# A change to a kernel

A Trainium2 kernel in raw Bass. Each change is traced through the code before it is run; then its result is given, and at the end why.

## The inputs

From the reference program:

~~~python
kernel_name = 'mk_adaln_ffn_d2_seqx_r4_22ac69'
~~~

The reference program's inputs, by name, type and shape:

~~~text
x: float32 [8, 256, 512]
cond_2048: float32 [8, 512]
L0_cond_W_emb: float32 [512, 1024]
L0_cond_b_emb: float32 [1024]
L0_cond_g_norm: float32 [512]
L0_cond_W_qkv: float32 [512, 1536]
L0_cond_g_q: float32 [32]
L0_cond_g_k: float32 [32]
L0_cond_W_out: float32 [512, 512]
L0_ffn_w_up_q: int32 [2048, 512]
L0_ffn_w_up_scale: float32 [2048, 8]
L0_ffn_b_up: float32 [2048]
L0_ffn_w_up_lora_a: float32 [512, 16]
L0_ffn_w_up_lora_b: float32 [16, 2048]
L0_ffn_w_down_q: int32 [512, 2048]
L0_ffn_w_down_scale: float32 [512, 32]
L0_ffn_b_down: float32 [512]
L0_ffn_w_down_lora_a: float32 [2048, 16]
L0_ffn_w_down_lora_b: float32 [16, 512]
L1_cond_coupling: float32 [512, 512]
L1_cond_bias: float32 [512]
L1_ffn_Wr: float32 [512, 8]
L1_ffn_Wg: float32 [8, 512, 352]
L1_ffn_Wu: float32 [8, 512, 352]
L1_ffn_Wd: float32 [8, 352, 512]
L1_ffn_Sg: float32 [512, 1408]
L1_ffn_Su: float32 [512, 1408]
L1_ffn_Sd: float32 [1408, 512]
L1_ffn_Wsg: float32 [512, 1]
~~~

## The kernel

This version passes the check below. Parts that the changes do not touch are left out, as marked.

~~~python
import concourse.bass as bass
from concourse import mybir
from contextlib import ExitStack
F32, F16, BF16, I32 = mybir.dt.float32, mybir.dt.float16, mybir.dt.bfloat16, mybir.dt.int32
ALU = mybir.AluOpType
ACT = mybir.ActivationFunctionType
AX = mybir.AxisListType
P = 128
E1, F1, FS = 8, 352, 1408
LANES = P // E1
TE = F1 // LANES
TS = FS // P
TILES = TE + TS
Q_BITS = 8
B, T, N = 8, 256, 512
NC = N // P
HEADS, DH = 16, 32
HPC = P // DH
# ... lines 19 to 24 left out
DT, EPSILON, ALPHA, BETA, CLAMP = 0.01, 0.08, 0.7, 0.8, 20.0
def layer0(nc, dram, xs, wk, w_split):
    ctx = ExitStack()
    with ctx:
        sb = lambda n, s, d=F32: ctx.enter_context(nc.sbuf_tensor(n, s, d))
# ... lines 30 to 43 left out
        work = sb("work", [P, 5 * NC * T])
        sq = work[:, 0:1024].rearrange("p (c t) -> p c t", c=NC)
# ... lines 46 to 64 left out
        late = sb("late", [P, 3 * NC * T])
# ... lines 66 to 71 left out
        bank = [ctx.enter_context(nc.psum_tensor(f"l0bank{i}", [P, 512], F32)) for i in range(8)]
        G, Rb, Ob, D = bank[0:2], bank[2:4], bank[4:6], bank[6:8]
        names = ("x_in xs_in emb_in qkv_in codes0 codes1 lora vec_in eye mm_ss mm_lora a_sqx a_rstd a_sq a_hr a_v a_exp a_up "
                 "p_nrm p_qk p_hr p_v p_s p_t p_pv p_ot p_wo p_up p_dn d_xn d_qk d_max d_pt d_o d_ot d_x1 d_x2 chain achain amps gch wo_in stage scaled half_in0 half_in1 half_out0 half_out1 half_read half_split gmax seq plseq plmul summed").split()
        S = {n: sem("l0_" + n) for n in names}
        block = ctx.enter_context(nc.Block())
        xv = xs[:, 0:NC * B * T].rearrange("p (c b t) -> p c b t", c=NC, b=B)
# ... lines 79 to 91 left out
        def _(sp):
# ... lines 93 to 98 left out
            for h in range(PIECES):
# ... lines 100 to 102 left out
                if h < PIECES // 2:
                    cols = slice(h % 2 * PIECE, h % 2 * PIECE + PIECE)
                    sp.dma_start(codes[u], dram["up_q"][:, h // 2, cols]).then_inc(codes_in[u], 16)
# ... lines 106 to 108 left out
                else:
                    hc = 2 * (h - PIECES // 2)
                    sp.dma_start(codes[u], dram["dn_q"][:, hc:hc + 2, :].rearrange("p a n -> p (a n)")).then_inc(codes_in[u], 16)
# ... lines 112 to 115 left out
                if h == 3:
                    sp.dma_start(w_out[:], dram["w_out"]).then_inc(S["wo_in"], 16)
            def load_half(tile, a, reads):
                sp.wait_ge(S["half_read"], reads)
                sp.sem_inc(S["seq"], 1)
                sp.dma_start(half_in[a][:], dram["w_tiles"][bass.ds(tile, 1), :, a * N:(a + 1) * N].rearrange("o p n -> (o p) n")).then_inc(half_loaded[a], 16)
# ... lines 122 to 124 left out
            with sp.Fori(0, TILES) as tile:
                for a in range(2):
                    load_half(tile, a, 2 * TILES + 2 * tile + a + 1)
                for a in range(2):
                    sp.wait_ge(S["half_split"], 2 * tile + a + 1)
                    sp.sem_inc(S["seq"], 1)
                    sp.dma_start(w_split[bass.ds(tile, 1), :, a * 2 * N:(a + 1) * 2 * N].rearrange("o p n -> (o p) n"),
                                 half_out[a][:].rearrange("p h n -> p (h n)")).then_inc(half_stored[a], 16)
            for a in range(2):
                sp.wait_ge(half_stored[a], 16 * TILES + 16)
        @block.gpsimd
        def _(pl):
            pl.sem_inc(S["half_read"], 2)
            for a in range(2):
                pl.sem_inc(half_stored[a], 16)
# ... lines 140 to 154 left out
            with pl.Fori(0, TILES) as tile:
                for a in range(2):
# ... lines 157 to 159 left out
                    pl.sem_inc(S["plseq"], 1)
                    pl.tensor_scalar(size, half_in[a][:], 0.0, 2.0, ALU.max, ALU.mult).then_inc(S["plmul"], 1)
                    pl.wait_ge(S["plmul"], n + 1)
                    pl.tensor_tensor(size, size, half_in[a][:], ALU.subtract).then_inc(S["half_read"], 1)
                    pl.wait_ge(S["half_read"], n + 3)
                    pl.tensor_tensor(bound, bound, size, ALU.add).then_inc(S["summed"], 1)
            pl.wait_ge(S["summed"], 2 * TILES + 1)
# ... lines 167 to 185 left out
            with pl.Fori(0, TILES) as tile:
                for a in range(2):
                    pl.wait_ge(half_loaded[a], 16 * (TILES + tile) + 16)
                    pl.wait_ge(half_stored[a], 16 * tile + 16)
                    pl.sem_inc(S["plseq"], 1)
                    pl.tensor_scalar(half_out[a][:, 0, :], half_in[a][:], wk[:, 0:1], None, ALU.mult)
                    pl.tensor_scalar(half_in[a][:], half_in[a][:], wk[:, 0:1], None, ALU.mult).then_inc(S["plmul"], 1)
                    pl.wait_ge(S["plmul"], 2 * TILES + 2 * tile + a + 1)
                    pl.tensor_tensor(half_out[a][:, 1, :], half_in[a][:], half_out[a][:, 0, :], ALU.subtract).then_inc(S["half_split"], 1)
                    pl.wait_ge(S["half_split"], 2 * tile + a + 1)
                    pl.sem_inc(S["half_read"], 1)
        @block.scalar
        def _(act):
            act.dma_start(xv[:, :, 0, :], dram["x"][:, :, 0, :]).then_inc(S["x_in"], 16)
            act.dma_start(w_qkv[:], dram["w_qkv"]).then_inc(S["qkv_in"], 16)
            act.dma_start(xv[:, :, 1:, :], dram["x"][:, :, 1:, :]).then_inc(S["xs_in"], 16)
# ... lines 202 to 210 left out
            def batch(b, ffn):
                act.activation(sq[:], xv[:, :, bass.ds(b, 1), :].rearrange("p c o t -> p c (o t)"), ACT.Square).then_inc(S["a_sqx"], 1)
                act.wait_ge(S["p_nrm"], b + 1)
                act.activation(rs[:, 0, :], Rb[0][:, 0:T], ACT.Ln, scale=1.0 / N, bias=eps).then_inc(S["achain"], 1)
                act.wait_ge(S["achain"], b * 5 + 1)
                act.activation(rs[:, 1, :], rs[:, 0, :], ACT.Exp, scale=-0.5).then_inc(S["a_rstd"], 1)
                def square(c):
                    act.wait_ge(S["p_qk"], b * NC + c + 1)
                    act.activation(sqh[:, c % 2], G[c % 2][:].rearrange("p (a t) -> p a t", a=2), ACT.Square).then_inc(S["a_sq"], 1)
                square(0)
                for c in range(NC):
# ... lines 222 to 224 left out
                    act.activation(rh[:, c % 2], Rb[c % 2][:].rearrange("p (a t) -> p a t", a=2), ACT.Ln, scale=1.0 / DH, bias=eps).then_inc(S["achain"], 1)
                    act.wait_ge(S["achain"], b * 5 + 2 + c)
                    act.activation(rh[:, c % 2], rh[:, c % 2], ACT.Exp, scale=-0.5).then_inc(S["a_hr"], 1)
                for i in range(2):
                    act.wait_ge(S["p_v"], b * 2 + i + 1)
                    act.activation(v[:, i, :], Ob[i][:], ACT.Copy).then_inc(S["a_v"], 1)
# ... lines 231 to 233 left out
                for h in range(HEADS):
# ... lines 235 to 239 left out
                    for qc in range(2):
                        ins = act.activation(pr[:, h % 2, qc, :], G[h % 2][:, qc * T:(qc + 1) * T], ACT.Exp,
                                             bias=nmax[:, h % 2, qc:qc + 1], accum_out=psum_e[:, h, qc:qc + 1])
# ... lines 243 to 250 left out
        def _(pe):
            mm = nc.tensor.matmul
# ... lines 253 to 292 left out
            def batch(b, ffn):
# ... lines 294 to 304 left out
                def head_norm(c):
# ... lines 306 to 308 left out
                    mm(Rb[c % 2][:], headones[:], sqh[:, c % 2].rearrange("p a t -> p (a t)"), start=True, stop=True).then_inc(S["p_hr"], 1)
# ... lines 310 to 390 left out
        def _(dve):
            count = [0]
            def link(ins, at=None):
                count[0] += 1
                ins.then_inc(S["chain"], 1)
                dve.wait_ge(S["chain"], count[0] if at is None else at + count[0])
# ... lines 397 to 403 left out
            base = count[0]
            KD = 2
            def restore(h):
# ... lines 407 to 409 left out
                dve.scalar_tensor_tensor(scales[u], codes[u], 7.5, scales[u], ALU.subtract, ALU.mult).then_inc(S["scaled"], 1)
# ... lines 411 to 419 left out
            def second(n, i):
                dve.wait_ge(S["p_dn"], n * 2 + i + 1)
                for c in (2 * i, 2 * i + 1):
                    slot = xv[:, c, bass.ds(n, 1), :].rearrange("p o t -> p (o t)")
                    ins = dve.scalar_tensor_tensor(slot, D[i][:, (c % 2) * T:(c % 2 + 1) * T], bias2[:, c:c + 1], slot, ALU.add, ALU.add)
                ins.then_inc(S["d_x2"], 1)
            def batch(b, ffn):
                count[0] = 0
                at = base + b * KD
# ... lines 429 to 434 left out
                for c in range(NC):
                    dve.wait_ge(S["a_hr"], b * NC + c + 1)
                    dve.scalar_tensor_tensor(qk[:, c, 0, :], G[c % 2][:, 0:T], g_q, rh[:, c % 2, 0, :], ALU.mult, ALU.mult)
                    dve.tensor_tensor(qk[:, c, 1, :], G[c % 2][:, T:2 * T], rh[:, c % 2, 1, :], ALU.mult).then_inc(S["d_qk"], 1)
                def row_max(h):
                    dve.wait_ge(S["p_s"], b * HEADS + h + 1)
                    dve.tensor_reduce(nmax[:, h % 2, :], G[h % 2][:].rearrange("p (a t) -> p a t", a=2), AX.X, ALU.max, negate=True).then_inc(S["d_max"], 1)
# ... lines 442 to 465 left out
                for i in range(2):
# ... lines 467 to 469 left out
                    dve.tensor_tensor(x1[:, 2 * i:2 * i + 2, :].rearrange("p a t -> p (a t)"), G[i][:], oT[:, 2 * i:2 * i + 2, :].rearrange("p a t -> p (a t)"), ALU.add).then_inc(S["d_x1"], 1)
# ... lines 471 to 476 left out
G = 32
NG = T // G
GT = G * B
W = NC * B
RK = [DT / 2, DT / 2, DT, DT / 6]
# ... lines 482 to 493 left out
def layer1(nc, dram, xs, wk, w_split, out):
    ctx = ExitStack()
    with ctx:
        sb = lambda n, s, d=F32: ctx.enter_context(nc.sbuf_tensor(n, s, d))
# ... lines 498 to 503 left out
        unshift = sb("unshift", [P, NC])
        state = [sb(f"state{s}", [P, W]) for s in range(4)]
# ... lines 506 to 509 left out
        sq = sb("sq1", [P, W]); cub = sb("cub", [P, W]); base = sb("base", [P, W]); part = sb("part", [P, W])
        cq, cp, cd = (sb(n, [P, 5, W]) for n in ("coef_q", "coef_p", "coef_d"))
        c2 = sb("coef2", [P, 3, W]); c3 = sb("coef3", [P, 2, W]); c4 = sb("coef4", [P, 2, W])
        A = [sb(f"lin{u}", [P, 5, W]) for u in range(2)]
# ... lines 514 to 516 left out
        zeros = sb("zeros", [P, 512], BF16)
        trace = sb("trace", [P, NC, G, B])
        qg = sb("qg", [P, NC, GT])
        qh = sb("qh", [P, 2, NC, GT], F16)
# ... lines 521 to 524 left out
        lanes = sb("lanes", [P, E1])
        rt = sb("rt", [P, 2, E1 + 1]); top = sb("top", [P, 2, 8]); topi = sb("topi", [P, 2, 8], mybir.dt.uint32); topf = sb("topf", [P, 2, 8])
        ex = sb("ex", [P, 2, E1 + 1]); es = sb("es", [P, 2, 4]); msk = sb("msk", [P, 2, 2, E1]); wide = sb("wide", [P, 2, 2, P])
        neg = sb("neg", [P, 2])
        gates = sb("gates", [P, 2, GT])
        sg = sb("sg", [P, GT]); ha = sb("ha", [P, GT]); hb = sb("hb", [P, GT]); hg = sb("hg", [P, 2, GT])
        oo = sb("oo", [P, NC, G, B])
        pscan = ctx.enter_context(nc.psum_tensor("pscan", [P, NC, 2, B], F32))
        pg = ctx.enter_context(nc.psum_tensor("pg", [P, 512], F32))
        pu = ctx.enter_context(nc.psum_tensor("pu", [P, 512], F32))
        pd = [ctx.enter_context(nc.psum_tensor(f"pd{i}", [P, 512], F32)) for i in range(2)]
        pr_ = ctx.enter_context(nc.psum_tensor("prouter", [P, 512], F32))
        names = ("cin vin eye par mx kps scale_rdy linit coef th_ready t32_ready sq_ready tl_ready ic_ready q_ready clip_ready pclip_ready e_ready "
                 "traced lin_ready copied q_high q_low dchain pchain wg0 wg1 wd0 wd1 up_done dn_done gate_done sg_ready ha_ready hb_ready hid_ready fin out_ready stored "
                 "spseq plseq dveseq rt_mm rt_max rt_exp rt_wide rt_tr gates_ready rchain rachain").split()
        S = {n: sem("l1_" + n) for n in names}
        wsem = [S["wg0"], S["wg1"]]; dsem = [S["wd0"], S["wd1"]]
        block = ctx.enter_context(nc.Block())
        v3 = lambda ap: ap.rearrange("p (c b) -> p c b", b=B)
        xv = xs[:, 0:NC * B * T].rearrange("p (c b t) -> p c b t", c=NC, b=B)
# ... lines 545 to 571 stand in the diff
        def _(sp):
            sp.dma_start(cT[:], dram["coupling"]).then_inc(S["cin"], 16)
            sp.dma_start(b_scan[:], dram["b_scan"]).then_inc(S["vin"], 16)
# ... lines 575 to 600 stand in the diff
            pl.memset(ident[:], 0.0).then_inc(S["eye"], 1)
            pl.wait_ge(S["eye"], 1)
            pl.affine_select(out=ident[:], in_=ident[:], compare_op=ALU.not_equal, fill=1.0, base=0,
                             pattern=[[-1, P]], channel_multiplier=1).then_inc(S["eye"], 1)
            for e in range(E1):
                pl.memset(lanes[:, e:e + 1], float(e))
# ... lines 607 to 615 left out
            pl.memset(zeros[:], 0.0).then_inc(S["coef"], 1)
            pl.wait_ge(S["mx"], 1)
            pl.partition_all_reduce(kp[:, 1:2], kp[:, 0:1], P, bass.bass_isa.ReduceOp.max).then_inc(S["par"], 1)
            pl.wait_ge(S["coef"], 1)
            rows = lambda ap, n: ap.unsqueeze(1).to_broadcast([P, n, W])
            K = 7
            def next_linear(t, u, k, at, pclips):
                dv = drive(t).unsqueeze(1).to_broadcast([P, 5, NC, B])
                pl.tensor_tensor(md[:].rearrange("p r (c b) -> p r c b", b=B), dv, cd[:].rearrange("p r (c b) -> p r c b", b=B), ALU.mult).then_inc(S["pchain"], 1)
                pl.wait_ge(S["pclip_ready"], pclips)
                pl.tensor_tensor(mp_[:], rows(pst[:], 5), cp[:], ALU.mult).then_inc(S["pchain"], 1)
                pl.wait_ge(S["pchain"], at + k + 2)
                pl.tensor_tensor(A[u][:], md[:], mp_[:], ALU.add).then_inc(S["lin_ready"], 1)
# ... lines 629 to 635 stand in the diff
                pl.wait_ge(S["clip_ready"], t + 1)
                pl.tensor_tensor(mq[:], rows(state[0][:], 4), cq[:, 1:5, :], ALU.mult).then_inc(S["pchain"], 1)
                pl.wait_ge(S["pchain"], at + 1)
                pl.tensor_tensor(A[u][:, 1:5, :], A[u][:, 1:5, :], mq[:], ALU.add).then_inc(S["e_ready"], 1)
                pl.wait_ge(S["q_ready"], t * 4 + 2)
                pl.tensor_tensor(ms[:], rows(state[1][:], 3), c2[:], ALU.mult).then_inc(S["pchain"], 1)
                pl.wait_ge(S["e_ready"], t * 3 + 1)
                pl.sem_inc(S["plseq"], 1)
                pl.wait_ge(S["pchain"], at + 2)
                pl.tensor_tensor(A[u][:, 2:5, :], A[u][:, 2:5, :], ms[:], ALU.add).then_inc(S["e_ready"], 1)
                pl.wait_ge(S["q_ready"], t * 4 + 3)
                pl.tensor_tensor(ms3[:], rows(state[2][:], 2), c3[:], ALU.mult).then_inc(S["pchain"], 1)
                pl.wait_ge(S["e_ready"], t * 3 + 2)
                pl.sem_inc(S["plseq"], 1)
                pl.wait_ge(S["pchain"], at + 3)
                pl.tensor_tensor(A[u][:, 3:5, :], A[u][:, 3:5, :], ms3[:], ALU.add).then_inc(S["pchain"], 1)
                pl.wait_ge(S["q_ready"], t * 4 + 4)
                pl.sem_inc(S["plseq"], 1)
                pl.wait_ge(S["pchain"], at + 4)
                pl.tensor_tensor(ms4[:], rows(state[3][:], 2), c4[:], ALU.mult).then_inc(S["pchain"], 1)
                pl.wait_ge(S["pchain"], at + 5)
                pl.tensor_tensor(A[u][:, 3:5, :], A[u][:, 3:5, :], ms4[:], ALU.add).then_inc(S["e_ready"], 1)
# ... lines 658 to 669 stand in the diff
                        act.wait_ge(S["q_ready"], t * 4 + s + 1)
                        act.activation(th[:, :, 0, :], v3(src[:]), ACT.Tanh).then_inc(S["th_ready"], 1)
                        act.activation(t32[:], src[:], ACT.Tanh).then_inc(S["t32_ready"], 1)
# ... lines 673 to 694 stand in the diff
            pe.wait_ge(S["eye"], 2)
            pe.wait_ge(S["vin"], 64)
            pe.wait_ge(S["scale_rdy"], 1)
            pe.wait_ge(S["coef"], 1)
            pe.sem_inc(S["up_done"], 2)
            pe.sem_inc(S["dn_done"], 2)
            def split_product(dst, slot, a, ks):
                for k in ks:
                    for w, q in ((0, 0), (0, 1), (1, 0)):
                        ins = mm(dst[:, 0:GT], wgu[:, slot, a, w, k, :], qh[:, q, k, :],
                                 start=(k == 0 and w == q), stop=(k == NC - 1 and w == 1))
                return ins
            def gate(slot, n, ks):
                if 0 in ks:
                    pe.wait_ge(wsem[slot], 16 * loads(slot, n))
                    pe.wait_ge(S["ha_ready"], n[0] * TILES + n[1] + 1)
                    pe.wait_ge(S["q_low"], n[0] + 1)
                ins = split_product(pg, slot, 0, ks)
                if NC - 1 in ks:
                    ins.then_inc(S["gate_done"], 1)
            def up(slot, n, ks):
                if 0 in ks:
                    pe.wait_ge(S["hb_ready"], n[0] * TILES + n[1] + 1)
                ins = split_product(pu, slot, 1, ks)
                if NC - 1 in ks:
                    ins.then_inc(S["up_done"], 1)
            def down(slot, seg, j, dloads, ms_):
                if 0 in ms_:
                    pe.wait_ge(S["hid_ready"], seg * TILES + j + 1)
                    pe.wait_ge(dsem[slot], dloads)
                for m in ms_:
                    ins = mm(pd[m // 2][:, (m % 2) * GT:(m % 2 + 1) * GT], wd[:, slot, m * P:(m + 1) * P], hg[:, slot, :],
                             start=False, stop=False, skip_group_check=True)
                if NC - 1 in ms_:
                    ins.then_inc(S["dn_done"], 1)
            def loads(slot, n):
                seg, i = n[0], n[2]
# ... lines 732 to 746 stand in the diff
                        for m in range(NC):
                            for k in range(NC):
                                mm(pscan[:, m, 0, :], clo[:, k, m * P:(m + 1) * P], th[:, k, 0, :], start=(m == 0 and k == 0), stop=False, skip_group_check=True)
                        pe.wait_ge(S["tl_ready"], t * 4 + s + 1)
                        for m in range(NC):
                            for k in range(NC):
                                ins = mm(pscan[:, m].rearrange("p a b -> p (a b)"), chi[:, k, m * P:(m + 1) * P], th[:, k].rearrange("p a b -> p (a b)"),
                                         start=False, stop=(k == NC - 1), skip_group_check=True)
# ... lines 755 to 782 stand in the diff
            def link(ins):
                setup[0] += 1
                ins.then_inc(S["rchain"], 1)
                dve.wait_ge(S["rchain"], setup[0])
            dve.wait_ge(S["cin"], 16)
            dve.tensor_reduce(kp[:, 0:1], cT[:].rearrange("p c n -> p (c n)"), AX.X, ALU.max, apply_absolute_value=True).then_inc(S["mx"], 1)
# ... lines 789 to 792 left out
            link(dve.reciprocal(kp[:, 3:4], kp[:, 2:3]))
            link(dve.tensor_scalar(kp[:, 3:4], kp[:, 3:4], SHIFT, None, ALU.mult))
            for s in range(4):
                link(dve.tensor_scalar(kp[:, 4 + s:5 + s], kp[:, 2:3], RK[s] / SHIFT, None, ALU.mult))
            link(dve.tensor_scalar(chi[:], cT[:], kp[:, 3:4], None, ALU.mult))
            link(dve.scalar_tensor_tensor(clo[:], cT[:], kp[:, 3:4], chi[:], ALU.mult, ALU.subtract))
            dve.wait_ge(S["vin"], 64)
            link(dve.tensor_scalar(unshift[:], b_scan[:], -1.0, ALPHA / BETA, ALU.mult, ALU.add))
            dve.tensor_scalar(pst[:], state[0][:], BETA, ALPHA, ALU.mult, ALU.subtract).then_inc(S["pclip_ready"], 1)
            link(dve.tensor_scalar(wk[:, 3:4], wk[:, 1:2], 0.5, None, ALU.mult))
            dve.sem_inc(S["scale_rdy"], 1)
            dve.sem_inc(S["q_ready"], 1)
# ... lines 805 to 861 stand in the diff
            def hidden_gate(seg, j, slot, row):
                n = seg * TILES + j
                dve.wait_ge(S["hb_ready"], n + 2)
# ... lines 865 to 872 stand in the diff
                    k[0] += 1
# ... lines 874 to 928 stand in the diff
        layer0(nc, dram, xs, wk, w_split)
        layer1(nc, dram, xs, wk, w_split, out)
def arranged(inputs, np):
    g = lambda n: np.asarray(inputs[n])
    rows = lambda a: a.reshape(a.shape[0] // P, P, *a.shape[1:])
    part = lambda a: np.moveaxis(rows(a), 0, 1)
    up_q, dn_q = g("L0_ffn_w_up_q").T, g("L0_ffn_w_down_q").T
    a = {
        "x": np.ascontiguousarray(part(g("x").transpose(2, 0, 1))),
        "w_emb": part(g("L0_cond_W_emb")), "w_qkv": part(g("L0_cond_W_qkv")), "w_out": part(g("L0_cond_W_out")),
        "up_q": part(up_q), "dn_q": part(dn_q), "up_s": g("L0_ffn_w_up_scale").T, "dn_s": g("L0_ffn_w_down_scale").T,
        "lora": np.stack([np.concatenate([g("L0_ffn_w_up_lora_a").T, g("L0_ffn_w_up_lora_b")], 1),
                          np.concatenate([g("L0_ffn_w_down_lora_a").T, g("L0_ffn_w_down_lora_b")], 1)]),
        "vecs": np.concatenate([part(g("cond_2048").T).reshape(P, NC * B), part(g("L0_cond_b_emb")), part(g("L0_cond_g_norm")),
                                part(g("L0_ffn_b_up")), np.tile(g("L0_cond_g_q"), HPC)[:, None], np.tile(g("L0_cond_g_k"), HPC)[:, None]], 1),
# ... lines 944 to 949 left out
    down = np.concatenate([g("L1_ffn_Wd").reshape(E1, TE, LANES, N).transpose(1, 0, 2, 3).reshape(TE, P, N), g("L1_ffn_Sd").reshape(TS, P, N)], 0)
# ... lines 951 to 969 left out
~~~

## The check

Each version is built for the chip and then run in the instruction-level simulator with its race detector on. The run must end, and the outputs must be finite and agree with the reference within bounds. A version can fail by a data race, a semaphore race, a deadlock, NaN or inf, wrong values, a read of memory that it has not written, or a refusal by the build. The simulator fills memory that was never written with NaN and refuses most reads of bytes that still belong to an earlier tile. The race detector takes semaphore waits and drains, with what follows from them, as order. Queue order serves between TensorE's matmuls and transposes, except in the row-tile case below; on another engine it does not order a compute instruction's write after an earlier compute instruction's read, whatever the distance. It also counts as data races, when nothing orders them, two engines on one PSUM bank and 32-partition quadrant, reads included; two matmuls from different row tiles of one tiling mode into one bank and quadrant; and two Pool instructions in which different Q7 cores both read or both write the same 16 partitions, the cores being counted from each operand's start partition. A wait on an engine's compute instruction covers its earlier compute instructions. Most reads of SBUF or PSUM bytes last written under another tensor's name are refused, padding included.

## Change 1, to the kernel above

~~~diff
--- before.py
+++ after.py
@@ -545,27 +545,24 @@
         def drive(t):
             return xs[:, bass.ds(t, NC * B * T)].rearrange("p (c b t) -> p c b t", c=NC, b=B)[:, :, :, 0]
         coefs = linear_terms()
-        def walk(eng, before, step, after):
+        def walk(eng, step, last_tile):
             with eng.Fori(0, G // 2) as i:
                 for u in range(2):
-                    step(None, i, u, 2 * i + u, True, False)
-            with eng.Fori(0, NG - 1) as seg:
-                before(seg)
-                for u in range(2):
-                    step(seg, 0, u, G + seg * G + u, True, True)
-                with eng.Fori(1, G // 2) as i:
+                    step(None, i, u, 2 * i + u, True, False, False)
+            def group(seg, scan, old):
+                if old:
+                    last_tile(seg - 1)
+                for i in range(2):
                     for u in range(2):
-                        step(seg, i, u, G + seg * G + 2 * i + u, True, True)
-                after(seg)
-            before(NG - 1)
-            for u in range(2):
-                step(NG - 1, 0, u, None, False, True)
-            with eng.Fori(1, G // 2) as i:
-                for u in range(2):
-                    step(NG - 1, i, u, None, False, True)
-            after(NG - 1)
-        def is_first(i, u):
-            return isinstance(i, int) and i == 0 and u == 0
+                        step(seg, i, u, G + seg * G + 2 * i + u, scan, True, old)
+                with eng.Fori(2, G // 2) as i:
+                    for u in range(2):
+                        step(seg, i, u, G + seg * G + 2 * i + u, scan, True, old)
+            group(0, True, False)
+            with eng.Fori(1, NG - 1) as seg:
+                group(seg, True, True)
+            group(NG - 1, False, True)
+            last_tile(NG - 1)
         def gate_row(i, u):
             return (i * 3) // 32 if u else (i * 3 - 3) // 32
         @block.sync
@@ -575,26 +572,38 @@
             sp.dma_start(wr[:], dram["w_router"]).then_inc(S["vin"], 16)
             sp.dma_start(state[0][:], dram["cond"]).then_inc(S["vin"], 16)
             sp.dma_start(qraw[:], dram["cond"]).then_inc(S["vin"], 16)
-            def load(tile, slot, done):
+            def load_up(tile, slot, done):
                 sp.wait_ge(S["up_done"], done)
                 sp.sem_inc(S["spseq"], 1)
                 sp.dma_start(wgu[:, slot].rearrange("p a h c f -> p (a h c f)"),
                              w_split[bass.ds(tile, 1), :, :].rearrange("o p n -> (o p) n")).then_inc(wsem[slot], 16)
+            def load_down(tile, slot, done):
                 sp.wait_ge(S["dn_done"], done)
                 sp.sem_inc(S["spseq"], 1)
                 sp.dma_start(wd[:, slot, :],
                              dram["w_tiles"][bass.ds(tile, 1), :, 2 * N:3 * N].rearrange("o p n -> (o p) n")).then_inc(dsem[slot], 16)
-            with sp.Fori(0, NG) as seg:
+            def store(seg):
+                sp.wait_ge(S["out_ready"], seg * NC + NC)
+                sp.sem_inc(S["spseq"], 1)
+                sp.dma_start(out[:, :, bass.ds(seg * G, G), :], oo[:]).then_inc(S["stored"], 16)
+            def group(seg, old):
                 done = seg * TILES + 2
-                load(0, 0, done)
-                load(1, 1, done - 1)
+                load_up(0, 0, done)
+                load_up(1, 1, done - 1)
+                load_down(1, 1, done - 1)
+                load_down(0, 0, done)
+                if old:
+                    store(seg - 1)
                 with sp.Fori(1, G // 2) as i:
                     for u in range(2):
-                        load(2 * i + u, u, done + 2 * i + u - 1)
-                load(TILES - 1, 0, done + TILES - 2)
-                sp.wait_ge(S["out_ready"], seg * NC + NC + 1)
-                sp.sem_inc(S["spseq"], 1)
-                sp.dma_start(out[:, :, bass.ds(seg * G, G), :], oo[:]).then_inc(S["stored"], 16)
+                        load_up(2 * i + u, u, done + 2 * i + u - 1)
+                        load_down(2 * i + u, u, done + 2 * i + u - 1)
+                load_up(TILES - 1, 0, done + TILES - 2)
+                load_down(TILES - 1, 0, done + TILES - 2)
+            group(0, False)
+            with sp.Fori(1, NG) as seg:
+                group(seg, True)
+            store(NG - 1)
             sp.wait_ge(S["stored"], 16 * (NG + 1))
         @block.gpsimd
         def _(pl):
@@ -629,7 +638,7 @@
                 pl.wait_ge(S["lin_ready"], t + 1)
                 pl.sem_inc(S["plseq"], 1)
             next_linear(0, 0, 0, 0, 1)
-            def step(seg, i, u, t, scan, tile):
+            def step(seg, i, u, t, scan, tile, old):
                 if not scan:
                     return
                 at = 2 + t * K
@@ -658,12 +667,12 @@
                 pl.wait_ge(S["e_ready"], t * 3 + 3)
                 pl.sem_inc(S["plseq"], 1)
                 next_linear(t + 1, 1 - u, 5, at, t + 2)
-            walk(pl, lambda seg: None, step, lambda seg: None)
+            walk(pl, step, lambda seg: None)
         @block.scalar
         def _(act):
             act.wait_ge(S["scale_rdy"], 1)
             nc.scalar.preload_act_table_set("exp_and_others")
-            def step(seg, i, u, t, scan, tile):
+            def step(seg, i, u, t, scan, tile, old):
                 for s in range(4):
                     if scan:
                         src = qraw if s == 0 else state[s]
@@ -673,22 +682,28 @@
                         if s == 0:
                             act.wait_ge(S["clip_ready"], t + 1)
                         act.activation(sq[:], state[s][:], ACT.Square).then_inc(S["sq_ready"], 1)
-                    if tile and s == 2:
-                        silu(seg * TILES + 2 * i + u)
+                    if tile:
+                        at = (i, u, s) if isinstance(i, int) else None
+                        if at == (0, 0, 0):
+                            act.wait_ge(S["traced"], seg * G + G)
+                            act.activation(qg[:], trace[:].rearrange("p c t b -> p c (t b)"), ACT.Copy).then_inc(S["copied"], 1)
+                        elif at == (0, 0, 1):
+                            act.wait_ge(S["up_done"], seg * TILES + 2)
+                            act.activation(qh[:, 0], trace[:].rearrange("p c t b -> p c (t b)"), ACT.Copy, scale=2.0 ** Q_BITS).then_inc(S["q_high"], 1)
+                        elif at == (0, 0, 3):
+                            act.wait_ge(S["rt_max"], seg + 1)
+                            for c in range(2):
+                                act.activation(ex[:, c, 0:E1], rt[:, c, 0:E1], ACT.Exp, bias=neg[:, c:c + 1], accum_out=es[:, c, 0:1])
+                                ins = act.activation(ex[:, c, E1:E1 + 1], rt[:, c, E1:E1 + 1], ACT.Exp, scale=-1.0)
+                            ins.then_inc(S["rt_exp"], 1)
+                        if at == (0, 1, 0):
+                            silu(seg * TILES)
+                        elif s == 2 and (at is None or at[:2] != (0, 0)):
+                            silu(seg * TILES + 2 * i + u)
             def silu(n):
                 act.wait_ge(S["gate_done"], n + 1)
                 act.activation(sg[:], pg[:, 0:GT], ACT.Tanh, scale=wk[:, 3:4]).then_inc(S["sg_ready"], 1)
-            def before(seg):
-                act.wait_ge(S["traced"], seg * G + G)
-                act.wait_ge(S["up_done"], seg * TILES + 2)
-                act.activation(qh[:, 0], trace[:].rearrange("p c t b -> p c (t b)"), ACT.Copy, scale=2.0 ** Q_BITS).then_inc(S["q_high"], 1)
-                act.activation(qg[:], trace[:].rearrange("p c t b -> p c (t b)"), ACT.Copy).then_inc(S["copied"], 1)
-                act.wait_ge(S["rt_max"], seg + 1)
-                for c in range(2):
-                    act.activation(ex[:, c, 0:E1], rt[:, c, 0:E1], ACT.Exp, bias=neg[:, c:c + 1], accum_out=es[:, c, 0:1])
-                    ins = act.activation(ex[:, c, E1:E1 + 1], rt[:, c, E1:E1 + 1], ACT.Exp, scale=-1.0)
-                ins.then_inc(S["rt_exp"], 1)
-            walk(act, before, step, lambda seg: silu(seg * TILES + TILES - 1))
+            walk(act, step, lambda seg: silu(seg * TILES + TILES - 1))
         @block.tensor
         def _(pe):
             mm = nc.tensor.matmul
@@ -732,15 +747,28 @@
                 return seg * (17 if slot == 0 else 16) + i + 1
             def down_loads(u, seg, i):
                 return 16 * (seg * 17 + i + 1) if u else 16 * (seg * 16 + i)
-            def step(seg, i, u, t, scan, tile):
+            def step(seg, i, u, t, scan, tile, old):
                 if tile:
                     n = (seg, 2 * i + u, i)
-                    dl = down_loads(u, seg, i)
-                    peeled = isinstance(i, int)
-                    slots = [lambda: (None if peeled else down(u, seg, 2 * i + u - 2, None, [3]), gate(u, n, [0, 1])),
+                    def part(j, ms_):
+                        g = seg if j < G // 2 else seg - 1
+                        down(j % 2, g, j, down_loads((j + 1) % 2, g, (j + 1) // 2), ms_)
+                    slots = [lambda: (down(u, seg, 2 * i + u - 2, None, [3]), gate(u, n, [0, 1])),
                              lambda: (gate(u, n, [2, 3]), up(u, n, [0])),
                              lambda: up(u, n, [1, 2, 3]),
-                             lambda: None if is_first(i, u) else down(1 - u, seg, 2 * i + u - 1, dl, [0, 1, 2])]
+                             lambda: down(1 - u, seg, 2 * i + u - 1, down_loads(u, seg, i), [0, 1, 2])]
+                    if isinstance(i, int) and (i, u) == (0, 0):
+                        slots = [lambda: (part(TILES - 3, [3]), part(TILES - 2, [0, 1])) if old else None,
+                                 lambda: (part(TILES - 2, [2, 3]) if old else None, route(seg)),
+                                 lambda: part(TILES - 1, [0, 1, 2]) if old else None,
+                                 lambda: (part(TILES - 1, [3]) if old else None, gate(0, n, [0, 1, 2, 3]))]
+                    elif isinstance(i, int) and (i, u) == (0, 1):
+                        slots = [lambda: up(0, (seg, 0, 0), [0, 1, 2, 3]),
+                                 lambda: gate(1, n, [0, 1, 2, 3]),
+                                 lambda: (up(1, n, [0, 1, 2, 3]), spread_gates(seg)),
+                                 lambda: clear(seg, old)]
+                    elif isinstance(i, int) and (i, u) == (1, 0):
+                        slots[0] = lambda: (part(0, [0, 1, 2, 3]), gate(0, n, [0, 1]))
                 for s in range(4):
                     if scan:
                         pe.wait_ge(S["th_ready"], t * 4 + s + 1)
@@ -755,28 +783,31 @@
                         ins.then_inc(S["ic_ready"], 1)
                     if tile:
                         slots[s]()
-            def before(seg):
+            def route(seg):
                 pe.wait_ge(S["copied"], seg + 1)
                 for c in range(2):
                     for k in range(NC):
                         ins = mm(pr_[:, 16 * c:16 * c + E1 + 1], qg[:, k, c * P:(c + 1) * P], wr[:, k, :], start=(k == 0), stop=(k == NC - 1))
                 ins.then_inc(S["rt_mm"], 1)
-                pe.wait_ge(S["out_ready"], seg * NC + 1)
-                for i in range(2):
-                    mm(pd[i][:], zeros[:, 0:P], zeros[:], start=True, stop=False, skip_group_check=True)
+            def spread_gates(seg):
                 pe.wait_ge(S["rt_wide"], seg + 1)
                 for r in range(2):
                     for c in range(2):
                         ins = nc.tensor.transpose(pr_[:, r * GT + c * P:r * GT + (c + 1) * P], wide[:, c, r, :], ident[:])
                 ins.then_inc(S["rt_tr"], 1)
-            def after(seg):
+            def clear(seg, old):
+                if old:
+                    pe.wait_ge(S["out_ready"], seg * NC)
+                for i in range(2):
+                    mm(pd[i][:], zeros[:, 0:P], zeros[:], start=True, stop=False, skip_group_check=True)
+            def last_tile(seg):
                 n = (seg, TILES - 1, 16)
                 gate(0, n, [0, 1, 2, 3])
                 up(0, n, [0, 1, 2, 3])
-                down(0, seg, TILES - 3, None, [3])
-                down(1, seg, TILES - 2, down_loads(0, seg, 16), [0, 1, 2, 3])
-                down(0, seg, TILES - 1, down_loads(1, seg, 16), [0, 1, 2, 3])
-            walk(pe, before, step, after)
+            walk(pe, step, last_tile)
+            down(0, NG - 1, TILES - 3, None, [3])
+            down(1, NG - 1, TILES - 2, down_loads(0, NG - 1, 16), [0, 1, 2, 3])
+            down(0, NG - 1, TILES - 1, down_loads(1, NG - 1, 16), [0, 1, 2, 3])
         @block.vector
         def _(dve):
             setup = [0]
@@ -805,57 +836,95 @@
             dve.sem_inc(S["clip_ready"], 1)
             dve.sem_inc(S["ha_ready"], 1)
             dve.sem_inc(S["hb_ready"], 1)
-            dve.sem_inc(S["out_ready"], 1)
             dve.sem_inc(S["stored"], 16)
             K = 13
-            def step(seg, i, u, t, scan, tile):
+            router = []
+            def step(seg, i, u, t, scan, tile, old):
                 k = [0]
                 def chain(ins, wait=True):
                     k[0] += 1
                     ins.then_inc(S["dchain"], 1)
                     if wait:
                         dve.wait_ge(S["dchain"], t * K + k[0])
+                at = (i, u) if tile and isinstance(i, int) else None
+                if at == (0, 0):
+                    router.clear()
+                    router.extend(route(seg))
                 for s in range(4):
-                    bulk = tile and not is_first(i, u)
-                    if bulk and not scan and s in (0, 2):
-                        (hidden_up if s == 0 else hidden_gate)(seg, 2 * i + u - 1, 1 - u, gate_row(i, u))
+                    gap, idle, late = [], [], []
+                    n = 2 * i + u
+                    if at == (0, 0):
+                        if old and s == 0:
+                            idle.append(lambda: hidden_up(seg - 1, TILES - 1, True))
+                        if old and s == 1:
+                            idle.append(lambda: hidden_gate(seg - 1, TILES - 1, 0, 1))
+                        if s == 2:
+                            idle.append(router[0])
+                        if s == 3:
+                            idle.append(lambda: low_parts(seg))
+                    elif at == (0, 1):
+                        idle.append(router[1 + s])
+                        if old:
+                            late.append(lambda: sums(seg - 1, s))
+                        if s == 0:
+                            late.append(lambda: act_gate(seg * TILES, True))
+                        if s == 1:
+                            late.append(lambda: hidden_up(seg, 0, True))
+                        if s == 2:
+                            late.append(lambda: act_gate(seg * TILES + 1, True))
+                    elif tile:
+                        if s == 0:
+                            if at == (1, 0):
+                                gap.append(lambda: hidden_gate(seg, 0, 0, 0))
+                            gap.append(lambda: hidden_up(seg, n - 1, at == (1, 0)))
+                        if s == 2:
+                            idle.append(lambda: hidden_gate(seg, n - 1, 1 - u, gate_row(i, u)))
+                            late.append(lambda: act_gate(seg * TILES + n))
                     if scan:
                         nxt = state[s + 1] if s < 3 else qraw
                         dve.wait_ge(S["t32_ready"], t * 4 + s + 1)
                         dve.tensor_tensor(th[:, :, 1, :], v3(t32[:]), th[:, :, 0, :], ALU.subtract).then_inc(S["tl_ready"], 1)
                         dve.wait_ge(S["sq_ready"], t * 4 + s + 1)
-                        if bulk and s == 0:
-                            chain(dve.scalar_tensor_tensor(cub[:], sq[:], -3.0, state[s][:], ALU.add, ALU.mult), False)
-                            hidden_up(seg, 2 * i + u - 1, 1 - u, None)
-                            dve.wait_ge(S["dchain"], t * K + k[0])
-                        else:
-                            chain(dve.scalar_tensor_tensor(cub[:], sq[:], -3.0, state[s][:], ALU.add, ALU.mult))
+                        chain(dve.scalar_tensor_tensor(cub[:], sq[:], -3.0, state[s][:], ALU.add, ALU.mult), False)
+                        for work in gap:
+                            work()
+                        dve.wait_ge(S["dchain"], t * K + k[0])
                         if s == 0:
                             chain(dve.scalar_tensor_tensor(base[:], cub[:], -RK[s] / 3, state[0][:], ALU.mult, ALU.add))
                             dve.wait_ge(S["lin_ready"], t + 1)
-                            chain(dve.tensor_tensor(base[:], base[:], A[u][:, 0, :], ALU.add))
+                            chain(dve.tensor_tensor(base[:], base[:], A[u][:, 0, :], ALU.add), False)
                         else:
                             dve.wait_ge(S["e_ready"], t * 3 + s)
-                            chain(dve.scalar_tensor_tensor(base[:], cub[:], -RK[s] / 3, A[u][:, s, :], ALU.mult, ALU.add), not (bulk and s == 2))
-                            if bulk and s == 2:
-                                hidden_gate(seg, 2 * i + u - 1, 1 - u, gate_row(i, u))
-                                dve.wait_ge(S["dchain"], t * K + k[0])
+                            chain(dve.scalar_tensor_tensor(base[:], cub[:], -RK[s] / 3, A[u][:, s, :], ALU.mult, ALU.add), False)
                         if s == 3:
                             dve.tensor_scalar(pst[:], A[u][:, 4, :], BETA * CLAMP - ALPHA, -BETA * CLAMP - ALPHA, ALU.min, ALU.max).then_inc(S["pclip_ready"], 1)
+                        for work in idle:
+                            work()
+                        dve.wait_ge(S["dchain"], t * K + k[0])
                         dve.wait_ge(S["ic_ready"], t * 4 + s + 1)
                         chain(dve.scalar_tensor_tensor(v3(part[:]), pscan[:, :, 1, :], kp[:, 4 + s:5 + s], v3(base[:]), ALU.mult, ALU.add))
                         dve.scalar_tensor_tensor(v3(nxt[:]), pscan[:, :, 0, :], kp[:, 4 + s:5 + s], v3(part[:]), ALU.mult, ALU.add).then_inc(S["q_ready"], 1)
                         if s == 3:
                             dve.wait_ge(S["q_ready"], t * 4 + 5)
                             dve.tensor_scalar(state[0][:], qraw[:], CLAMP, -CLAMP, ALU.min, ALU.max).then_inc(S["clip_ready"], 1)
+                            if at == (0, 0):
+                                dve.wait_ge(S["copied"], seg + 1)
+                                dve.wait_ge(S["q_high"], seg + 1)
                             dve.tensor_scalar(trace[:, :, bass.ds(2 * i + u, 1), :].rearrange("p c o b -> p c (o b)"), v3(qraw[:]), CLAMP, -CLAMP, ALU.min, ALU.max).then_inc(S["traced"], 1)
-                    if tile and s == 2:
-                        act_gate(seg * TILES + 2 * i + u)
-            def act_gate(n):
+                    else:
+                        for work in gap + idle:
+                            work()
+                    for work in late:
+                        work()
+            def act_gate(n, at_once=False):
+                if at_once:
+                    dve.wait_ge(S["hb_ready"], n + 1)
                 dve.wait_ge(S["sg_ready"], n + 1)
                 dve.scalar_tensor_tensor(ha[:], sg[:], 1.0, pg[:, 0:GT], ALU.add, ALU.mult).then_inc(S["ha_ready"], 1)
-            def hidden_up(seg, j, slot, row):
+            def hidden_up(seg, j, at_once=False):
                 n = seg * TILES + j
+                if at_once and not (isinstance(n, int) and n == 0):
+                    dve.wait_ge(S["hid_ready"], n)
                 dve.wait_ge(S["up_done"], n + 3)
                 dve.wait_ge(S["ha_ready"], n + 2)
                 dve.scalar_tensor_tensor(hb[:], pu[:, 0:GT], wk[:, 1:2], ha[:], ALU.mult, ALU.mult).then_inc(S["hb_ready"], 1)
@@ -865,8 +934,16 @@
                 dve.wait_ge(S["dn_done"], n + 2 if isinstance(j, int) and j == 0 else n + 1)
                 g = gates[:, bass.ds(row, 1), :].rearrange("p o t -> p (o t)") if not isinstance(row, int) else gates[:, row, :]
                 dve.scalar_tensor_tensor(hg[:, slot, :], hb[:], wk[:, 1:2], g, ALU.mult, ALU.mult).then_inc(S["hid_ready"], 1)
+            def low_parts(seg):
+                dve.wait_ge(S["q_high"], seg + 1)
+                dve.scalar_tensor_tensor(qh[:, 1], trace[:].rearrange("p c t b -> p c (t b)"), 2.0 ** Q_BITS, qh[:, 0], ALU.mult, ALU.subtract).then_inc(S["q_low"], 1)
+            def sums(seg, c):
+                dve.wait_ge(S["dn_done"], seg * TILES + TILES + 2)
+                dve.wait_ge(S["stored"], 16 * seg + 16)
+                dve.scalar_tensor_tensor(oo[:, c], pd[c // 2][:, (c % 2) * GT:(c % 2 + 1) * GT].rearrange("p (t b) -> p t b", b=B), unshift[:, c:c + 1],
+                                         xv[:, c, :, bass.ds(seg * G, G)].rearrange("p b t -> p t b"), ALU.add, ALU.add).then_inc(S["out_ready"], 1)
             RL = 10
-            def before(seg):
+            def route(seg):
                 k = [0]
                 base_ = setup[0]
                 def chain(ins, wait=True):
@@ -874,55 +951,54 @@
                     ins.then_inc(S["rchain"], 1)
                     if wait:
                         dve.wait_ge(S["rchain"], base_ + seg * RL + k[0])
-                dve.wait_ge(S["q_high"], seg + 1)
-                dve.wait_ge(S["up_done"], seg * TILES + 2)
-                dve.scalar_tensor_tensor(qh[:, 1], trace[:].rearrange("p c t b -> p c (t b)"), 2.0 ** Q_BITS, qh[:, 0], ALU.mult, ALU.subtract).then_inc(S["q_low"], 1)
-                dve.wait_ge(S["copied"], seg + 1)
-                dve.wait_ge(S["rt_mm"], seg + 1)
-                chain(dve.tensor_copy(rt[:], pr_[:, 0:32].rearrange("p (c e) -> p c e", c=2)[:, :, 0:E1 + 1]))
-                dve.sem_inc(S["dveseq"], 1)
-                for c in range(2):
-                    ins = dve.max(top[:, c, :], rt[:, c, 0:E1])
-                chain(ins)
-                dve.sem_inc(S["dveseq"], 1)
-                for c in range(2):
-                    dve.max_index(topi[:, c, :], top[:, c, :], rt[:, c, 0:E1])
-                dve.tensor_scalar(neg[:], top[:, :, 0:1].rearrange("p c o -> p (c o)"), -1.0, None, ALU.mult).then_inc(S["rt_max"], 1)
-                dve.wait_ge(S["rt_max"], seg + 1)
-                chain(dve.tensor_copy(topf[:], topi[:]))
-                for c in range(2):
-                    ins = dve.tensor_scalar(msk[:, c, 0, :], lanes[:], topf[:, c, 0:1], None, ALU.is_equal)
-                chain(ins)
-                for c in range(2):
-                    ins = dve.scalar_tensor_tensor(msk[:, c, 1, :], lanes[:], topf[:, c, 1:2], msk[:, c, 0, :], ALU.is_equal, ALU.add)
-                chain(ins)
-                dve.wait_ge(S["rt_exp"], seg + 1)
-                chain(dve.tensor_scalar(es[:, :, 1:2], es[:, :, 0:1], 2.0, None, ALU.mult), False)
-                chain(dve.tensor_scalar(es[:, :, 2:3], ex[:, :, E1:E1 + 1], 1.0, 2.0, ALU.add, ALU.mult))
-                chain(dve.reciprocal(es[:, :, 1:3], es[:, :, 1:3]))
-                for c in range(2):
-                    ins = dve.scalar_tensor_tensor(msk[:, c, 0, :], msk[:, c, 1, :], es[:, c, 1:2], ex[:, c, 0:E1], ALU.mult, ALU.mult)
-                chain(ins)
-                for c in range(2):
-                    dve.tensor_copy(wide[:, c, 0, :].rearrange("p (e r) -> p e r", r=LANES), msk[:, c, 0, :].unsqueeze(2).to_broadcast([P, E1, LANES]))
-                    ins = dve.tensor_copy(wide[:, c, 1, :], es[:, c, 2:3].to_broadcast([P, P]))
-                ins.then_inc(S["rt_wide"], 1)
-                dve.wait_ge(S["rt_tr"], seg + 1)
-                chain(dve.tensor_copy(gates[:].rearrange("p a t -> p (a t)"), pr_[:]))
-                dve.sem_inc(S["dveseq"], 1)
-                assert k[0] == RL, k
-            def after(seg):
-                hidden_up(seg, TILES - 2, 1, 1)
+                def largest():
+                    dve.wait_ge(S["rt_mm"], seg + 1)
+                    chain(dve.tensor_copy(rt[:], pr_[:, 0:32].rearrange("p (c e) -> p c e", c=2)[:, :, 0:E1 + 1]))
+                    dve.sem_inc(S["dveseq"], 1)
+                    for c in range(2):
+                        ins = dve.max(top[:, c, :], rt[:, c, 0:E1])
+                    chain(ins)
+                    dve.sem_inc(S["dveseq"], 1)
+                    for c in range(2):
+                        dve.max_index(topi[:, c, :], top[:, c, :], rt[:, c, 0:E1])
+                    dve.tensor_scalar(neg[:], top[:, :, 0:1].rearrange("p c o -> p (c o)"), -1.0, None, ALU.mult).then_inc(S["rt_max"], 1)
+                def chosen():
+                    dve.wait_ge(S["rt_max"], seg + 1)
+                    chain(dve.tensor_copy(topf[:], topi[:]))
+                    for c in range(2):
+                        ins = dve.tensor_scalar(msk[:, c, 0, :], lanes[:], topf[:, c, 0:1], None, ALU.is_equal)
+                    chain(ins)
+                    for c in range(2):
+                        ins = dve.scalar_tensor_tensor(msk[:, c, 1, :], lanes[:], topf[:, c, 1:2], msk[:, c, 0, :], ALU.is_equal, ALU.add)
+                    chain(ins)
+                def weights():
+                    dve.wait_ge(S["rt_exp"], seg + 1)
+                    chain(dve.tensor_scalar(es[:, :, 1:2], es[:, :, 0:1], 2.0, None, ALU.mult), False)
+                    chain(dve.tensor_scalar(es[:, :, 2:3], ex[:, :, E1:E1 + 1], 1.0, 2.0, ALU.add, ALU.mult))
+                    chain(dve.reciprocal(es[:, :, 1:3], es[:, :, 1:3]))
+                    for c in range(2):
+                        ins = dve.scalar_tensor_tensor(msk[:, c, 0, :], msk[:, c, 1, :], es[:, c, 1:2], ex[:, c, 0:E1], ALU.mult, ALU.mult)
+                    chain(ins)
+                def widened():
+                    for c in range(2):
+                        dve.tensor_copy(wide[:, c, 0, :].rearrange("p (e r) -> p e r", r=LANES), msk[:, c, 0, :].unsqueeze(2).to_broadcast([P, E1, LANES]))
+                        ins = dve.tensor_copy(wide[:, c, 1, :], es[:, c, 2:3].to_broadcast([P, P]))
+                    ins.then_inc(S["rt_wide"], 1)
+                def spread():
+                    dve.wait_ge(S["rt_tr"], seg + 1)
+                    chain(dve.tensor_copy(gates[:].rearrange("p a t -> p (a t)"), pr_[:]))
+                    dve.sem_inc(S["dveseq"], 1)
+                    assert k[0] == RL, k
+                return [largest, chosen, weights, widened, spread]
+            def last_tile(seg):
+                hidden_up(seg, TILES - 2)
                 hidden_gate(seg, TILES - 2, 1, 1)
                 act_gate(seg * TILES + TILES - 1)
-                hidden_up(seg, TILES - 1, 0, 1)
-                hidden_gate(seg, TILES - 1, 0, 1)
-                dve.wait_ge(S["dn_done"], seg * TILES + TILES + 2)
-                dve.wait_ge(S["stored"], 16 * seg + 16)
-                for c in range(NC):
-                    dve.scalar_tensor_tensor(oo[:, c], pd[c // 2][:, (c % 2) * GT:(c % 2 + 1) * GT].rearrange("p (t b) -> p t b", b=B), unshift[:, c:c + 1],
-                                             xv[:, c, :, bass.ds(seg * G, G)].rearrange("p b t -> p t b"), ALU.add, ALU.add).then_inc(S["out_ready"], 1)
-            walk(dve, before, step, after)
+            walk(dve, step, last_tile)
+            hidden_up(NG - 1, TILES - 1, True)
+            hidden_gate(NG - 1, TILES - 1, 0, 1)
+            for c in range(NC):
+                sums(NG - 1, c)
 def build(nc, dram, out):
     w_split = nc.dram_tensor("w_split", (TILES, P, 4 * N), F16, kind="Internal").ap()
     with nc.sbuf_tensor("xs", [P, NC * B * T + T], F32) as xs, nc.sbuf_tensor("wk", [P, 4], F32) as wk:
~~~

### Trace

1. Hunks in diff order.
 - `walk`: steps i=0 and i=1 become Python-int steps, `Fori(2, 16)` follows. Tile 32 moves into `last_tile(seg-1)` at the head of the next group. The last part of down(30), down(31) and down(32) move into the next group's step (0,0).
 - SP: `load` is split into `load_up`/`load_down`. The store of seg-1 sits inside group seg and waits `out_ready` at seg*NC.
 - Pool: signature only.
 - ACT: `qg`, `qh[:,0]`, and the router Exp go to (0,0) s=0, 1, 3. silu(0) goes to (0,1) s=0.
 - PE: `part`, `route`, `spread_gates`, `clear`; banks pd, pr_, pg, pu.
 - DVE: the `out_ready` seed is removed. gap/idle/late lists are added, with `at_once` waits, `low_parts`, `sums`, and the router in five pieces.

2. Constants: LANES=16, TE=22, TILES=33, G=32, NG=8. The prologue runs t=0..31. group(0) runs t=32..63, the Fori covers seg 1..6, and group(7) has no scan. The last scan t is 32+192+31=255, so there are 256 steps. ACT's wait `traced` at seg*G+G is 32 for seg 0, which is the prologue's count.

3. Does `dchain` keep K=13? s=0 chains cub, base, base, part = 4. The others chain cub, base, part = 3 each. The total is 13. The removed waits return as `dve.wait_ge(S["dchain"], t * K + k[0])` after gap and after idle, before cub or base is used. The router chains 2+3+4+0+1=10=RL in the order largest, chosen, weights, widened, spread. The assert runs in the last piece and holds.

4. Weight loads. `loads` for slot 0 gives 17*seg+i+1, and tiles 0,2..32 are 17 loads. Slot 1 has 16. `load_up(j)` waits `up_done` at seg*33+j+1, which is up(j-2), since up(n) leaves n+3. `load_down(j)` is the same with `dn_done`. Within `part`:
 - j=31: `down_loads(0,g,16)` = 16*(16g+16), the 16th load of slot 1.
 - j=32: 16*(17g+17).
 - j=0: 16*(17g+1).
 All three agree. No slot's next DMA starts before its previous count has been waited for, so the increments do not mix.

5. Can SP's order block PE? load_down(32) waits for down(30), whose `[3]` part is in the next (0,0) s=0. load_up(32) precedes it, so gate(32) in `last_tile` is not blocked. load_up(0) of the next group comes after it and is needed only at (0,0) s=3. store(seg-1) needs sums 0..3, finished at (0,1) s=3. SP then loads tile 2, needed at (1,0) s=0. Nothing on the way to the sums needs tile 2.

6. Boundary step (0,0), seg=1, flat numbers. `last_tile(0)`: gate(32) needs ha_ready 33, given by act_gate(31). up(32) needs hb_ready 33, from hidden_up(31). hidden_gate(31) needs dn_done 32, which is down(29), finished in step 31 s=0. act_gate(32) needs silu(32), which needs gate(32). Then:
 - s=0: PE finishes down(30), dn_done 33, and starts down(31) after hid_ready 32. DVE hidden_up(32) waits hid_ready 32, up_done 35, ha_ready 34; all are given.
 - s=1: hidden_gate(32) waits dn_done 33. PE finishes down(31), and `route` waits for `copied` from ACT s=0.
 - s=2: DVE `largest` waits rt_mm. PE part(32) needs hid_ready 33.
 - s=3: `low_parts` waits q_high from ACT s=1. PE finishes down(32), dn_done 35; gate(33) needs q_low 2, which DVE issues before its ic_ready wait.
 PE issues each s's scan product before its slot, so no cycle closes.

7. Step (0,1). s=0: up(0) needs hidden_up of the prior 32. silu(0) needs gate(0). `act_gate(...,True)` waits hb_ready and sg_ready. s=1: gate(1) needs act_gate(0); hidden_up(0) needs up(0). s=2: up(1) needs hidden_up(0), then `spread_gates` needs rt_wide, which DVE sets in idle before waiting ic_ready. act_gate(1) needs silu(1). s=3: `spread` waits rt_tr from PE's s=2. `clear` waits out_ready seg*4, met by late sums(seg-1,3), while DVE's ic_ready for s=3 was issued before `clear`. All run forward.

8. Step (1,0). The DVE gap: hidden_gate(0) waits dn_done n+2, the prior tile 32 (seg 0: the PE seed 2). hidden_up(1) with `at_once` waits hid_ready, so hb is read before it is overwritten. PE `part(0,[0,1,2,3])` then meets hid_ready. At s=3 down(1)[0,1,2] follows, and (1,1) s=0 does its `[3]`. hidden_gate(1) takes slot 1 and gate_row(1,0)=0. The row first becomes 1 at j=22 (i=11, u=1: 33//32) and j=23 (i=12, u=0: 33//32).

9. Is `trace` overwritten while read? DVE's low_parts reads all of it at (0,0) s=3, and slot 0 is written in the same s. Queue order does not serve here. Between them `chain(...part...)` is issued after low_parts and waited, which covers the earlier instruction. ACT's two reads are covered by `dve.wait_ge(S["copied"], seg + 1)` and the q_high wait.

10. qh: ACT writes half 0 after up_done seg*33+2, which is up(32) of the old segment. DVE writes half 1 after q_high, so PE's old reads are behind it by the same wait. qg's old reader is route; rt_mm led to rt_max, which ACT waited for.

11. Same-engine reuse in group 7, where no chains help but the router's. `gates` is rewritten at (0,1) s=3 after hidden_gate(32) read it. sums(6,0) waited dn_done for down(32), which waited hid_ready, so it is ordered. ha: every act_gate follows an hb_ready wait for the preceding hidden_up. hb in the Fori: hidden_up(n) waits ha_ready n+2, incremented by act_gate(n), issued after hidden_gate(n-1).

12. PSUM. pd: sums read it after dn_done; `clear` waits for all four; the first product into it is part(0) later. In group 0 `clear` needs no wait, since nobody has read pd. Per the Trainium skill's PSUM page, a start matmul clears the bits of its bank, and the zero product sets them on all columns, so later adds accumulate. pr_: transposes follow rt_wide, after `largest` copied it; the next route follows many hid_ready waits after spread. pg: gate(0) follows act_gate(32), which had waited for ACT's read through sg_ready.

13. Store. sums(seg) waits stored 16*seg+16: seed 16 for seg 0, 128 for seg 7 after store(6) in group(7). SP ends on 144 = 16+8*16. The removed `out_ready` seed matches the new thresholds seg*4+4 and seg*4.

14. Tail. last_tile(7) gives gate/up(32) and act_gate(32). PE then does down(30)[3], down(31), down(32). DVE's hidden_up(32), hidden_gate(32) and sums wait on these in that order, with no cycle.

15. Weighing. Every place followed is ordered and the counts agree. The riskiest new access is the trace slot 0 write after low_parts' read on the same engine, closed by the waited part chain plus the copied/q_high waits. The left-out lines are not touched. The forecast is a pass, with residual doubt over the many rearranged waits.

Verdict before the run: it passes the check (chance of passing: 88 in 100).

### Result

The version passed the check.

## Why change 1 passed

A near version failed with a data race:

~~~text
RaceCondition: Single-core race (core 0)
WRITE(ha) without proper synchronization with prior op READ(ha) which is DVE instruction #7551, but this WRITE is only synchronized with DVE instructions through #7549.
Prior Instruction I-8546 : DVE TensorScalarPtr wait:S[l1_ha_ready]>=233 out=[dt.float32@hb_set:[[256, 128], [1, 256]]] in=[dt.float32@pu_set:[[512, 128], [1, 256]], dt.float32@wk_set+1:[[4, 128], [1, 1]], dt.float32@ha_set:[[256, 128], [1, 256]]] op0=AluOpType.mult reverse0=False op1=AluOpType.mult reverse1=False apply_transpose=False is_tensor_scalar_addr=False is_scalar_tensor_tensor=True is_tensor_tensor_scan=False negate_second_output=False  update:S[l1_hb_ready]++1
[cut]
~~~

From that version to this one:

~~~diff
--- before.py
+++ after.py
@@ -868,9 +868,9 @@
                             late.append(lambda: sums(seg - 1, s))
                         if s == 0:
-                            late.append(lambda: act_gate(seg * TILES))
+                            late.append(lambda: act_gate(seg * TILES, True))
                         if s == 1:
                             late.append(lambda: hidden_up(seg, 0, True))
                         if s == 2:
-                            late.append(lambda: act_gate(seg * TILES + 1))
+                            late.append(lambda: act_gate(seg * TILES + 1, True))
                     elif tile:
                         if s == 0:
@@ -917,10 +917,12 @@
                     for work in late:
                         work()
-            def act_gate(n):
+            def act_gate(n, at_once=False):
+                if at_once:
+                    dve.wait_ge(S["hb_ready"], n + 1)
                 dve.wait_ge(S["sg_ready"], n + 1)
                 dve.scalar_tensor_tensor(ha[:], sg[:], 1.0, pg[:, 0:GT], ALU.add, ALU.mult).then_inc(S["ha_ready"], 1)
             def hidden_up(seg, j, at_once=False):
                 n = seg * TILES + j
-                if at_once:
+                if at_once and not (isinstance(n, int) and n == 0):
                     dve.wait_ge(S["hid_ready"], n)
                 dve.wait_ge(S["up_done"], n + 3)
~~~

The easiest place to break is `ha` in step (0,1) of the last group, where `scan` is False and the `dchain` waits between pieces are gone. At s=1 `hidden_up(seg, 0, True)` reads `ha`; at s=2 `act_gate(seg * TILES + 1, True)` rewrites it on the same engine.

The near version's message names the read by `wait:S[l1_ha_ready]>=233`. The code waits `n + 2`, so n = 231 = 7·33, tile 0 of group 7. The message cuts off the writer; it is likely `act_gate(232)`. Without the flag that call waits only for `sg_ready` 233. That leads back through `silu` and `gate_done` to gate(232), which needs `ha_ready` 233, an increment made before the read. Nothing covers the read.

Now `dve.wait_ge(S["hb_ready"], n + 1)` waits for 233. With the seed of 1, `hidden_up(231)` makes exactly that increment when it completes. The rule comes from the check's text and the message: outside TensorE, queue order does not order a compute instruction's write after an earlier compute instruction's read. In the Fori steps the `hb_ready` wait in `hidden_gate` does the same job. The flag on `act_gate(seg * TILES)` repeats a wait that `hidden_gate(seg - 1, TILES - 1, 0, 1)` already made; in group 0, which has no such call, the seed meets it. Skipping the `hid_ready` wait at n = 0 removes only a wait for 0.

On a chip. No chip run of this version is shown, and a pass in the simulator leaves that open.

The trace in hindsight. The forecast was right. Step 11 decided it: "every act_gate follows an hb_ready wait for the preceding hidden_up", looked at in group 7, "where no chains help". That is the access in the near version's message. Step 7 had already noted the new wait.

One sentence of step 4 is too wide: `load_up(j)` waits for seg*33+j+1 only from j=2 on. `load_up(0, 0, done)` waits for seg*33+2 and `load_up(1, 1, done - 1)` for seg*33+1, the old group's tiles 32 and 31, and the two `load_down` calls do the same, so the order still holds. The other counts agree on recount: `dchain` 13, router chain 10, `down_loads` for tiles 0, 31 and 32, `dn_done` 35 after tile 32, `stored` 144.

Step 15 ranked the write of `trace` slot 0 as riskiest. Its protection is real, but the near run shows that `ha` is the narrower place. The pass settles the doubt over the rearranged waits as far as the check goes. No step rested on a left-out line.

To carry over. When pieces of work move between steps of a software pipeline, take the trip in which the interleaved work is absent, and for each buffer rewritten on a non-TensorE engine find a wait that cannot be met before the last reader has completed, or an explicit drain.
